# A change to a kernel

A Trainium2 kernel in raw Bass. Each change is traced through the code before it is run; then its result is given, and at the end why.

## The kernel

This version passes the check below. Lines that stand in the diff are not repeated here, as marked.

~~~python
from contextlib import ExitStack
import concourse.bass as bass
from concourse import mybir
F32 = mybir.dt.float32
F32R = mybir.dt.float32r
BF16 = mybir.dt.bfloat16
ALU = mybir.AluOpType
ACT = mybir.ActivationFunctionType
AX_X = mybir.AxisListType.X
P = 128
BANK = 512
C_CLAMP = 0.5
EPS = 1e-6
def build(nc, x, cond, bias, conv_w, cond_w, ffn_w, ffn_b, ffn_a, ffn_bm, p_scores, out):
    N, C, L = x.shape
    CO, CI, K = conv_w.shape
    G = C // CI
    OG = CO // G
    PAD = K // 2
    S = P // CI
    J = L // S
    D = cond.shape[1]
    O = ffn_w.shape[0]
    E, _, R = ffn_a.shape
    ER = E * R
    NB = 4
# ... lines 27 to 38 stand in the diff
        def sb(name, shape, dt=F32):
            return ctx.enter_context(nc.sbuf_tensor(name, shape, dt))
        def sem(name):
            return ctx.enter_context(nc.semaphore(name))
        wt_hi, wt_lo = (sb(f"wt_{h}", [P, S, O], F32R) for h in ("hi", "lo"))
        a_hi, a_lo = (sb(f"a_{h}", [P, S, ER], F32R) for h in ("hi", "lo"))
        pb_hi, pb_lo = (sb(f"pb_{h}", [P, O], F32R) for h in ("hi", "lo"))
        toep_hi, toep_lo = (sb(f"toep_{h}", [P, G, 2, P], F32R) for h in ("hi", "lo"))
        row_add = sb("row_add", [P, G, N])
# ... lines 48 to 114 stand in the diff
        def steps(engine, step):
            with engine.Fori(0, STEPS // 2 - 1) as pair:
# ... lines 117 to 126 stand in the diff
                return value if isinstance(value, int) else sp.snap(value)
            def load_w(ob):
# ... lines 129 to 137 stand in the diff
                             p_scores[e:e + 1].rearrange("(a b) -> a b", a=1).partition_broadcast(R)
# ... lines 139 to 179 stand in the diff
                store(STEPS - 2, 0, w)
            for w in range(W2):
                store(STEPS - 1, 1, w)
            for w in range(W2):
                sp.wait_ge(stored[0][w], 16 * (STEPS // 2))
                sp.wait_ge(stored[1][w], 16 * (STEPS // 2) + 16)
        @block.tensor
        def _(pe):
            def three(ps, pairs, first=True, last=True):
                for i, (lh, ll, rh, rl) in enumerate(pairs):
                    for k, (a, b) in enumerate(((lh, rh), (lh, rl), (ll, rh))):
# ... lines 191 to 253 stand in the diff
                rows, cols = slice(w * P, (w + 1) * P), slice(h * BANK, (h + 1) * BANK)
                mm = three(z_ps[:, h, :],
                           [(yT_hi[:, par, q, rows], yT_lo[:, par, q, rows],
                             wt_hi[:, q, cols], wt_lo[:, q, cols]) for q in (2 * part, 2 * part + 1)],
                           first=(part == 0), last=(part == 3))
                if part == 3:
                    mm.then_inc(z_done, 1)
            def m(f, w):
                if w == 0:
                    pe.wait_ge(u_lo_ready, f + 1)
                pe.wait_ge(m_free, W2 * f + w + 1)
                rows = slice(w * P, (w + 1) * P)
                for h in range(H):
                    cols = slice(h * BANK, (h + 1) * BANK)
                    mm = three(m_ps[:, h, :],
                               [(u_hi[:, rows], u_lo[:, rows], pb_hi[:, cols], pb_lo[:, cols])])
# ... lines 270 to 280 stand in the diff
            pe.wait_ge(small_copied, 3)
            for g in range(G):
                pe.matmul(side[:, N * g:N * (g + 1)], cw_wide[:, g, :, :].rearrange("d q o -> d (q o)"),
                          condT[:, 0:N], start=True, stop=False)
                mm = pe.matmul(side[:, N * g:N * (g + 1)],
                               bias_wide[:, g, :, :].rearrange("d q o -> d (q o)"), ones[:, :],
# ... lines 287 to 362 stand in the diff
            for w in range(W2):
                for h in range(H):
                    for part in range(4):
                        z(STEPS - 1, 1, w, h, part)
                m(STEPS - 1, w)
        @block.scalar
# ... lines 369 to 393 stand in the diff
            def square_z(f, w):
                act.wait_ge(z_biased, 4 * f + 2 * w + 2)
                act.activation(squares[:, :], zb[:, w, :], ACT.Square,
                               accum_out=ssq[:, w, 0:1]).then_inc(squared, 1)
            def square_m(f, w):
                act.wait_ge(squared, 4 * f + 2 * w + 1)
                act.wait_ge(m_done, W2 * f + w + 1)
                act.activation(squares[:, :], m_ps[:, :, :].rearrange("p h c -> p (h c)"), ACT.Square,
                               accum_out=ssq[:, w, 1:2]).then_inc(squared, 1)
            act.wait_ge(small_turned, 1)
# ... lines 404 to 448 stand in the diff
            u_high(STEPS - 1)
            for w in range(W2):
                square_z(STEPS - 1, w)
                square_m(STEPS - 1, w)
        @block.vector
# ... lines 454 to 493 stand in the diff
            def z_bias(f, w, h):
                dve.wait_ge(z_done, 4 * f + 2 * w + h + 1)
                cols = slice(h * BANK, (h + 1) * BANK)
                dve.tensor_tensor(zb[:, w, cols], z_ps[:, h, :], b_rows[:, cols],
                                  ALU.add).then_inc(z_biased, 1)
                dve.wait_ge(z_biased, 4 * f + 2 * w + h + 1)
                dve.sem_inc(z_free, 1)
            def finish(f, par, w):
                tile = W2 * f + w
                dve.wait_ge(norms_ready, tile + 1)
                dve.tensor_scalar(den[:, w:w + 1], norms[:, w, 1:2], EPS, 1 / C_CLAMP,
                                  ALU.add, ALU.mult).then_inc(gamma_steps, 1)
                dve.wait_ge(gamma_steps, 3 * tile + 1)
                dve.reciprocal(rden[:, w:w + 1], den[:, w:w + 1]).then_inc(gamma_steps, 1)
                dve.wait_ge(gamma_steps, 3 * tile + 2)
                dve.tensor_scalar(gamma[:, w:w + 1], norms[:, w, 0:1], rden[:, w:w + 1], 1.0,
                                  ALU.mult, ALU.min).then_inc(gamma_steps, 1)
                dve.wait_ge(gamma_steps, 3 * tile + 3)
                dve.wait_ge(x_added, tile + 1)
                dve.scalar_tensor_tensor(x_keep[:, par, w, :], m_ps[:, :, :].rearrange("p h c -> p (h c)"),
                                         gamma[:, w:w + 1], x_keep[:, par, w, :],
                                         ALU.mult, ALU.add).then_inc(out_ready, 1)
                dve.wait_ge(out_ready, tile + 1)
# ... lines 517 to 531 stand in the diff
                            .to_broadcast([1, G, S, OG])).then_inc(small_copied, 1)
            dve.wait_ge(small_copied, 2)
            dve.tensor_copy(cw_wide[:, :, :, :],
                            condT[:, N:N + CO].rearrange("d (g o) -> d g o", g=G).unsqueeze(2)
                            .to_broadcast([D, G, S, OG])).then_inc(small_copied, 1)
# ... lines 537 to 556 stand in the diff
                dst = (slice(None), slice(4 * h, 4 * h + 4), slice(ob * P, (ob + 1) * P))
                rest(wt_lo[dst], w_banks[k % 4].rearrange("p (q o) -> p q o", q=4),
# ... lines 559 to 604 stand in the diff
            u_low(STEPS - 1)
            for w in range(W2):
                for h in range(H):
                    z_bias(STEPS - 1, w, h)
                finish(STEPS - 1, 1, w)
        @block.gpsimd
        def _(pool):
            def add_x(f, par, w):
                pool.wait_ge(z_biased, 4 * f + 2 * w + 2)
                pool.tensor_tensor(x_keep[:, par, w, :], x_keep[:, par, w, :], zb[:, w, :],
                                   ALU.add).then_inc(x_added, 1)
            def roots(f, w):
                pool.wait_ge(squared, 4 * f + 2 * w + 2)
                pool.tensor_tensor(norms[:, w, :], ssq[:, w, :], half[:, :], ALU.pow).then_inc(norms_ready, 1)
            pool.memset(ident[:, :], 0.0).then_inc(ident_zero, 1)
# ... lines 620 to 625 stand in the diff
                    t = pair * 2 + (2 - par)
                    for w in range(W2):
                        add_x(t - 1, 1 - par, w)
                        roots(t - 1, w)
            for f, par in ((STEPS - 2, 0), (STEPS - 1, 1)):
                for w in range(W2):
                    add_x(f, par, w)
                    roots(f, w)
_INS = ["x", "cond_128", "fside_S_0", "L0_cond_weight", "L0_cond_c_weight", "L0_ffn_W", "L0_ffn_b",
        "L0_ffn_A", "L0_ffn_B", "L0_ffn_p_scores"]
def kernel(**inputs):
    import numpy as np
    import concourse.bacc as bacc
    from concourse.bass_utils import run_bass_kernel_spmd
    nc = bacc.Bacc("TRN2", target_bir_lowering=False, num_devices=1)
    arrays, args = {}, []
    for name in _INS:
        a = np.ascontiguousarray(inputs[name])
        arrays[f"in_{name}"] = a
        args.append(nc.dram_tensor(f"in_{name}", a.shape, mybir.dt.from_np(a.dtype), kind="ExternalInput").ap())
    shape = inputs["x"].shape
    out = nc.dram_tensor("out", shape, F32, kind="ExternalOutput").ap()
    build(nc, *args, out)
    r = run_bass_kernel_spmd(nc, [arrays], core_ids=[0])
    return r.results[0]["out"]
~~~

## The check

Each version is built for the chip and then run in the instruction-level simulator with its race detector on. The run must end, and the outputs must be finite and agree with the reference within bounds. A version can fail by a data race, a semaphore race, a deadlock, NaN or inf, wrong values, a read of memory that it has not written, or a refusal by the build. The simulator fills memory that was never written with NaN and refuses most reads of bytes that still belong to an earlier tile.

## Change 1, to the kernel above

~~~diff
--- before.py
+++ after.py
@@ -27,12 +27,15 @@
     W2 = NB * C // P
     NT = NB // W2
     STEPS = N // NB
-    XP = L + 2 * PAD
+    XP = L + PAD
     JE = J + 2
     OB = O // P
     H = O // BANK
     SLOTS = 2 * S + S - 1
-    assert J == P and OG * S == P and ER == P and S == 2 * PAD and H == 2 and G == NB == 4
+    Q0 = S // 4
+    JB = J // 32
+    KT = JB * Q0
+    assert KT == S and J == P and OG * S == P and ER == P and S == 2 * PAD and H == 2 and G == NB == 4
     x_tiles = x.rearrange("(t w n) c l -> (t w) (n c) l", w=W2, n=NT)
     out_tiles = out.rearrange("(t w n) c l -> (t w) (n c) l", w=W2, n=NT)
     with ExitStack() as ctx:
@@ -48,67 +51,69 @@
         b_rows = sb("b_rows", [P, O])
         x_in = sb("x_in", [P, W2, XP])
         x_keep = sb("x_keep", [P, 2, W2, L])
-        xT = sb("xT", [P, NB * G, S, CI])
-        xs_hi, xs_lo = (sb(f"xs_{h}", [P, G, NB, JE], F32R) for h in ("hi", "lo"))
-        y = sb("y", [P, G, NB, J])
-        yT_hi, yT_lo = (sb(f"yT_{h}", [P, 2, S, W2 * P], F32R) for h in ("hi", "lo"))
+        xq = sb("xq", [P, W2 * L])
+        xe = sb("xe", [P, W2 * L])
+        xs_hi, xs_lo = (sb(f"xs_{h}", [P, NB, G, JE], F32R) for h in ("hi", "lo"))
+        y = sb("y", [P, 2, NB, J])
+        yt = sb("yt", [P, 2, NB, J])
+        yT_hi, yT_lo = (sb(f"yT_{h}", [P, 2, KT, W2 * P], F32R) for h in ("hi", "lo"))
         u_hi, u_lo = (sb(f"u_{h}", [P, W2 * P], F32R) for h in ("hi", "lo"))
         zb = sb("zb", [P, W2, O])
         squares = sb("squares", [P, O], BF16)
         ident = sb("ident", [P, P])
-        same_i = sb("same_i", [P, CI])
-        same_ng = sb("same_ng", [P, P // CI])
-        edge_l = sb("edge_l", [P, W2, S, CI])
         half = sb("half", [P, 2])
         ssq = sb("ssq", [P, W2, 2])
         norms = sb("norms", [P, W2, 2])
         den = sb("den", [P, W2])
         rden = sb("rden", [P, W2])
         gamma = sb("gamma", [P, W2])
-        shifts = zb[0:CI, :, :].rearrange("p w c -> p (w c)")[:, 0:SLOTS * CO].rearrange(
-            "p (m o) -> p m o", o=CO)
-        conv_nat = sb("conv_nat", [CO, CI * K])
-        cond_nat = sb("cond_nat", [N, D])
-        cond_w_nat = sb("cond_w_nat", [CO, D])
         condT = sb("condT", [D, N + CO])
-        cw_wide = y[:, 2, :, :].rearrange("p (g a) j -> p g (a j)", g=G).rearrange("p g (q o) -> p g q o", q=S)
-        bias_wide = y[0:1, 3, :, :].rearrange("p (g a) j -> p g (a j)", g=G).rearrange(
-            "p g (q o) -> p g q o", q=S)
         bias_nat = sb("bias_nat", [1, CO])
         ones = sb("ones", [1, N])
         p_col = sb("p_col", [P, 1])
-        a_nat = sb("a_nat", [P, E, S * R])
-        toep_nat = y[:, 0:2, :, :].rearrange("p c n j -> p c (n j)")
+        w_sorted = sb("w_sorted", [P, 2, KT // 2, P])
+        shifts = x_keep[0:CI, 0, :, :].rearrange("p w l -> p (w l)")[:, 0:SLOTS * CO].rearrange(
+            "p (m o) -> p m o", o=CO)
+        rest_of_keep = x_keep[:, 0, :, :].rearrange("p w l -> p (w l)")[:, SLOTS * CO:]
+        conv_nat = rest_of_keep[0:CO, 0:CI * K]
+        cond_nat = rest_of_keep[0:N, CI * K:CI * K + D]
+        cond_w_nat = rest_of_keep[0:CO, CI * K + D:CI * K + 2 * D]
+        toep_nat = y[:, :, :, :].rearrange("p c n j -> p c (n j)")
+        wide = yt[:, :, :, :].rearrange("p b n j -> p b (n j)").rearrange("p b (g q o) -> p b g q o", g=G, q=S)
+        cw_wide, bias_wide = wide[:, 0, :, :, :], wide[0:1, 1, :, :, :]
         w_slots = [x_keep[:, 1, 0, :], x_keep[:, 1, 1, :], zb[:, 0, :], zb[:, 1, :]]
-        b_nat = sb("b_nat", [P, O])
+        a_nat = w_slots[0].rearrange("p (e q r) -> p e q r", e=E, q=S)
+        a_wide = w_slots[2].rearrange("p (q e r) -> p q e r", e=E, q=S)
+        a_sorted = w_slots[3].rearrange("p (k x) -> p k x", k=KT)
+        b_nat = w_slots[1]
         z_ps = ctx.enter_context(nc.psum_tensor("z_ps", [P, H, BANK], F32))
         m_ps = ctx.enter_context(nc.psum_tensor("m_ps", [P, H, BANK], F32))
-        ring = [ctx.enter_context(nc.psum_tensor(f"ring{i}", [P, BANK], F32)) for i in range(3)]
+        conv_ps = [ctx.enter_context(nc.psum_tensor(f"conv_ps{i}", [P, BANK], F32)) for i in range(3)]
         side = ctx.enter_context(nc.psum_tensor("side", [P, BANK], F32))
         w_banks = [z_ps[:, 0, :], z_ps[:, 1, :], m_ps[:, 0, :], m_ps[:, 1, :]]
         small_loaded, b_rows_loaded = sem("small_loaded"), sem("b_rows_loaded")
-        a_loaded, b_loaded = sem("a_loaded"), sem("b_loaded")
+        a_loaded, b_loaded, a_exchanged = sem("a_loaded"), sem("b_loaded"), sem("a_exchanged")
         w_loaded = [sem(f"w_loaded{i}") for i in range(len(w_slots))]
-        ident_zero, ident_ready, masks_ready = sem("ident_zero"), sem("ident_ready"), sem("masks_ready")
+        ident_zero, ident_ready = sem("ident_zero"), sem("ident_ready")
         consts_set, pads_zero = sem("consts_set"), sem("pads_zero")
         small_turned, small_copied = sem("small_turned"), sem("small_copied")
         shifts_ready, toep_loaded = sem("shifts_ready"), sem("toep_loaded")
         row_add_sum, toep_hi_ready, toep_ready = sem("row_add_sum"), sem("toep_hi_ready"), sem("toep_ready")
-        w_turned, w_hi_ready, w_ready = sem("w_turned"), sem("w_hi_ready"), sem("w_ready")
-        a_hi_ready, pb_scaled, pb_hi_ready, ab_ready = (
-            sem(s) for s in ("a_hi_ready", "pb_scaled", "pb_hi_ready", "ab_ready"))
-        t1_done, t2_done, edge_done, conv_done, t3_done = (
-            sem(s) for s in ("t1_done", "t2_done", "edge_done", "conv_done", "t3_done"))
-        u_done, z_done, m_done = sem("u_done"), sem("z_done"), sem("m_done")
-        t1_copied, t2_hi, edge_hi, t3_hi, u_hi_ready = (
-            sem(s) for s in ("t1_copied", "t2_hi", "edge_hi", "t3_hi", "u_hi_ready"))
-        squared = sem("squared")
-        edge_l_ready, t2_lo, edge_lo, conv_biased, t3_lo, u_lo_ready = (
-            sem(s) for s in ("edge_l_ready", "t2_lo", "edge_lo", "conv_biased", "t3_lo", "u_lo_ready"))
+        w_sorted_ready, w_turned, w_hi_ready, w_ready = (
+            sem(s) for s in ("w_sorted_ready", "w_turned", "w_hi_ready", "w_ready"))
+        a_widened, a_hi_ready, pb_scaled, pb_hi_ready, ab_ready = (
+            sem(s) for s in ("a_widened", "a_hi_ready", "pb_scaled", "pb_hi_ready", "ab_ready"))
+        conv_done, u_done, z_done, m_done = sem("conv_done"), sem("u_done"), sem("z_done"), sem("m_done")
+        x_edge_hi, x_hi_ready, y_hi_ready, u_hi_ready, squared = (
+            sem(s) for s in ("x_edge_hi", "x_hi_ready", "y_hi_ready", "u_hi_ready", "squared"))
+        x_ended, x_turned, x_back, x_edge_lo, x_cleared = (
+            sem(s) for s in ("x_ended", "x_turned", "x_back", "x_edge_lo", "x_cleared"))
+        x_kept, x_lo_ready, conv_biased, y_turned, y_lo_ready, u_lo_ready = (
+            sem(s) for s in ("x_kept", "x_lo_ready", "conv_biased", "y_turned", "y_lo_ready", "u_lo_ready"))
         z_biased, gamma_steps, out_ready = sem("z_biased"), sem("gamma_steps"), sem("out_ready")
         z_free, m_free = sem("z_free"), sem("m_free")
-        x_kept = sem("x_kept")
         x_added, norms_ready = sem("x_added"), sem("norms_ready")
+        exchanged = sem("exchanged")
         x_loaded = [sem(f"x_loaded{w}") for w in range(W2)]
         stored = [[sem(f"stored{s}{w}") for w in range(W2)] for s in range(2)]
         block = ctx.enter_context(nc.Block())
@@ -117,10 +122,24 @@
                 step(pair * 2 + 1, 1, pair + 1)
                 step(pair * 2 + 2, 0, pair + 1)
             step(STEPS - 1, 1, STEPS // 2)
+        def lower(v):
+            return v[0:P // 2]
+        def x_half(g0):
+            return xq[:, :].rearrange("p (a jb g0 jf) -> p a g0 jb jf", jb=JB, g0=2, jf=32)[:, :, g0, :, :]
+        x_column0 = lower(xq[:, :].rearrange("p (a jb g0 jf) -> p a g0 jb jf", jb=JB, g0=2, jf=32)[:, :, :, 0, 0])
+        def xs_parts(v, g0):
+            return v[:, :, :, 0:J].rearrange("p n (gp g0) (jb jf) -> p (n gp) g0 jb jf", g0=2, jf=32)[:, :, g0, :, :]
+        def xs_last(v):
+            return lower(v[:, :, :, J].rearrange("p n (gp g0) -> p (n gp) g0", g0=2))
+        def toep_part(c, q0):
+            hi, lo = (v[:, :, c, :].rearrange("p g (qq q0 o) -> p g qq q0 o", qq=4, q0=Q0)[:, :, :, q0, :]
+                      for v in (toep_hi, toep_lo))
+            nat = toep_nat[:, c, :].rearrange("p (q0 qq g o) -> p q0 g qq o", q0=Q0, qq=4, g=G)
+            return hi, lo, nat[:, q0, :, :, :]
         @block.sync
         def _(sp):
             def load_x(tile, w):
-                sp.dma_start(x_in[:, w, PAD:PAD + L],
+                sp.dma_start(x_in[:, w, PAD:XP],
                              x_tiles[bass.ds(tile, 1), :, :].rearrange("a p l -> (a p) l")
                              ).then_inc(x_loaded[w], 16)
             def snapped(value):
@@ -129,9 +148,9 @@
                 sp.dma_start(w_slots[ob % 4], ffn_w[ob * P:(ob + 1) * P, :]).then_inc(w_loaded[ob % 4], 16)
             for w in range(W2):
                 sp.sem_inc(stored[1][w], 16)
-            sp.dma_start(conv_nat[:, :], conv_w.rearrange("o i k -> o (i k)")).then_inc(small_loaded, 16)
-            sp.dma_start(cond_nat[:, :], cond).then_inc(small_loaded, 16)
-            sp.dma_start(cond_w_nat[:, :], cond_w).then_inc(small_loaded, 16)
+            sp.dma_start(conv_nat, conv_w.rearrange("o i k -> o (i k)")).then_inc(small_loaded, 16)
+            sp.dma_start(cond_nat, cond).then_inc(small_loaded, 16)
+            sp.dma_start(cond_w_nat, cond_w).then_inc(small_loaded, 16)
             sp.dma_start(bias_nat[:, :], bias.rearrange("(a o) -> a o", a=1)).then_inc(small_loaded, 16)
             for e in range(E):
                 sp.dma_start(p_col[e * R:(e + 1) * R, :],
@@ -139,41 +158,64 @@
                              ).then_inc(small_loaded, 16)
             for w in range(W2):
                 load_x(w, w)
+            def load_next(t, w):
+                tile, turned, kept = (snapped(v) for v in (W2 * t + W2 + w, 4 * t + 2 * w + 2, W2 * t + w + 1))
+                sp.wait_ge(x_turned, turned)
+                sp.wait_ge(x_kept, kept)
+                load_x(tile, w)
+            def exchange(t):
+                first = isinstance(t, int) and t == 0
+                turned, free = (snapped(v) for v in (4 * t + 4, t))
+                sp.wait_ge(x_turned, turned)
+                if not first:
+                    sp.wait_ge(x_back, free)
+                for a in range(4):
+                    for b in range(4):
+                        src = xq[32 * a:32 * a + 32, :].rearrange("p (w b x) -> p w b x", w=W2, b=4)
+                        dst = xe[32 * b:32 * b + 32, :].rearrange("p (w a x) -> p w a x", w=W2, a=4)
+                        sp.dma_start(dst[:, :, a, :], src[:, :, b, :]).then_inc(exchanged, 16)
             for ob in range(2):
                 load_w(ob)
-            sp.dma_start(a_nat[:, :, :], ffn_a.rearrange("e (j q) r -> j e (q r)", q=S)).then_inc(a_loaded, 16)
-            sp.dma_start(b_nat[:, :], ffn_bm.rearrange("e r o -> (e r) o")).then_inc(b_loaded, 16)
-            sp.dma_start(b_rows[:, :], ffn_b.rearrange("(a o) -> a o", a=1).partition_broadcast(P)
-                         ).then_inc(b_rows_loaded, 16)
             sp.wait_ge(shifts_ready, 3)
             for s in range(S):
                 for c in range(2):
                     m = 2 * S - 1 - S * c - s
                     sp.dma_start(toep_nat[s * CI:(s + 1) * CI, c, :],
                                  shifts[:, m:m + S, :].rearrange("i m o -> i (m o)")).then_inc(toep_loaded, 16)
-            sp.wait_ge(toep_loaded, 16 * 2 * S)
             for ob in range(2, 4):
                 load_w(ob)
+            exchange(0)
+            for w in range(W2):
+                load_next(0, w)
             for ob in range(4, OB):
-                sp.wait_ge(w_turned, 2 * (ob - 4) + 2)
+                sp.wait_ge(w_sorted_ready, 2 * (ob - 3))
                 load_w(ob)
-            def load_next(t):
-                for w in range(W2):
-                    tile, read, used = (snapped(v) for v in (W2 * t + W2 + w, 4 * t + 2 * w + 2, W2 * t + w + 1))
-                    sp.wait_ge(t1_done, read)
-                    sp.wait_ge(edge_l_ready, used)
-                    sp.wait_ge(x_kept, used)
-                    load_x(tile, w)
+            sp.dma_start(b_rows[:, :], ffn_b.rearrange("(a o) -> a o", a=1).partition_broadcast(P)
+                         ).then_inc(b_rows_loaded, 16)
+            sp.wait_ge(w_sorted_ready, 10)
+            sp.dma_start(a_nat, ffn_a.rearrange("e (j q) r -> j e q r", q=S)).then_inc(a_loaded, 16)
+            sp.wait_ge(w_sorted_ready, 12)
+            sp.dma_start(b_nat, ffn_bm.rearrange("e r o -> (e r) o")).then_inc(b_loaded, 16)
+            sp.wait_ge(a_widened, 1)
+            sp.wait_ge(w_sorted_ready, 2 * OB)
+            for jb in range(JB):
+                for q in range(S):
+                    q0, qq = divmod(q, 4)
+                    sp.dma_start(a_sorted[32 * qq:32 * qq + 32, jb * Q0 + q0, :],
+                                 a_wide[32 * jb:32 * jb + 32, q, :, :].rearrange("p e r -> p (e r)")
+                                 ).then_inc(a_exchanged, 16)
             def store(f, par, w):
                 tile, whole = (snapped(v) for v in (W2 * f + w, W2 * f + w + 1))
                 sp.wait_ge(out_ready, whole)
                 sp.dma_start(out_tiles[bass.ds(tile, 1), :, :].rearrange("a p l -> (a p) l"),
                              x_keep[:, par, w, :]).then_inc(stored[par][w], 16)
-            load_next(0)
+            exchange(1)
             with sp.Fori(0, STEPS // 2 - 1) as pair:
                 for par in (1, 0):
                     t = pair * 2 + (2 - par)
-                    load_next(t)
+                    for w in range(W2):
+                        load_next(t, w)
+                    exchange(t + 1)
                     for w in range(W2):
                         store(t - 1, 1 - par, w)
             for w in range(W2):
@@ -191,63 +233,23 @@
                         mm = pe.matmul(ps, a, b, start=(first and i == 0 and k == 0),
                                        stop=(last and i == len(pairs) - 1 and k == 2))
                 return mm
-            def ring_free(use, t):
-                if use >= 3:
-                    kind, n = divmod(use - 3, 4)
-                    pe.wait_ge((t1_copied, t2_lo, conv_biased, t3_lo)[kind], 4 * t + n + 1)
-                elif not (isinstance(t, int) and t == 0):
-                    pe.wait_ge(t3_lo, 4 * t - 4 + (4, 2, 3)[use])
-            def t1(t, k):
-                w, half_s = divmod(k, 2)
-                bank = ring[k % 3]
-                if half_s == 0:
-                    pe.wait_ge(x_loaded[w], 16 * t + 16)
-                ring_free(k, t)
-                for a in range(4):
-                    s = 4 * half_s + a
-                    tr = pe.transpose(bank[:, a * P:(a + 1) * P], x_in[:, w, s:s + S * (J - 1) + 1:S],
-                                      ident[:, :])
-                tr.then_inc(t1_done, 1)
-            def t2(t, n):
-                bank = ring[(4 + n) % 3]
-                pe.wait_ge(t1_copied, 4 * t + 2 * (n // NT) + 2)
-                ring_free(4 + n, t)
-                for g in range(G):
-                    tr = pe.transpose(bank[:, g * P:(g + 1) * P],
-                                      xT[:, n * G + g, :, :].rearrange("p s i -> p (s i)"), ident[:, :])
-                tr.then_inc(t2_done, 1)
-            def edge(t):
-                pe.wait_ge(edge_l_ready, W2 * t + W2)
-                if not (isinstance(t, int) and t == 0):
-                    pe.wait_ge(u_lo_ready, t)
-                for w in range(W2):
-                    mm = pe.matmul(side[:, 256 + 8 * w:256 + 8 * w + 8],
-                                   edge_l[:, w, :, :].rearrange("p s i -> p (s i)"), same_ng[:, :],
-                                   start=True, stop=True)
-                mm.then_inc(edge_done, 1)
             def conv(t, g):
-                bank = ring[(8 + g) % 3]
+                first = isinstance(t, int) and t == 0
                 if g == 0:
-                    pe.wait_ge(t2_lo, 4 * t + 4)
-                    pe.wait_ge(edge_lo, t + 1)
-                ring_free(8 + g, t)
-                three(bank[:, :].rearrange("p (n j) -> p n j", n=NB),
+                    pe.wait_ge(x_lo_ready, W2 * t + W2)
+                if g == 3:
+                    pe.wait_ge(conv_biased, 4 * t + 1)
+                elif not first:
+                    pe.wait_ge(conv_biased, 4 * t - 4 + (4, 2, 3)[g])
+                three(conv_ps[g % 3][:, :].rearrange("p (n j) -> p n j", n=NB),
                       [(toep_hi[:, g, c, :], toep_lo[:, g, c, :],
-                        xs_hi[:, g, :, c:c + J], xs_lo[:, g, :, c:c + J]) for c in range(2)]
+                        xs_hi[:, :, g, c:c + J], xs_lo[:, :, g, c:c + J]) for c in range(2)]
                       ).then_inc(conv_done, 1)
-            def t3(t, g):
-                bank = ring[(12 + g) % 3]
-                pe.wait_ge(conv_biased, 4 * t + g + 1)
-                ring_free(12 + g, t)
-                for n in range(NB):
-                    tr = pe.transpose(bank[:, n * P:(n + 1) * P], y[:, g, n, :], ident[:, :])
-                tr.then_inc(t3_done, 1)
             def u(f, par):
-                pe.wait_ge(t3_lo, 4 * f + 4)
-                pe.wait_ge(edge_lo, f + 1)
+                pe.wait_ge(y_lo_ready, 4 * f + 4)
                 three(side[:, 0:W2 * P],
                       [(a_hi[:, q, :], a_lo[:, q, :], yT_hi[:, par, q, :], yT_lo[:, par, q, :])
-                       for q in range(S)]).then_inc(u_done, 1)
+                       for q in range(KT)]).then_inc(u_done, 1)
             def z(f, par, w, h, part):
                 if part == 0:
                     pe.wait_ge(z_free, 4 * f + 2 * w + h + 1)
@@ -270,11 +272,11 @@
                 mm.then_inc(m_done, 1)
             pe.wait_ge(ident_ready, 1)
             pe.wait_ge(small_loaded, 16 * (4 + E))
-            pe.transpose(side[:, 0:N], cond_nat[:, :], ident[0:N, 0:N])
-            pe.transpose(side[:, N:N + CO], cond_w_nat[:, :], ident[0:CO, 0:CO]).then_inc(small_turned, 1)
-            taps = conv_nat[:, :].rearrange("o (i k) -> o k i", k=K)
+            pe.transpose(side[:, 0:N], cond_nat, ident[0:N, 0:N])
+            pe.transpose(side[:, N:N + CO], cond_w_nat, ident[0:CO, 0:CO]).then_inc(small_turned, 1)
+            taps = conv_nat.rearrange("o (i k) -> o k i", k=K)
             for slot in range(K):
-                bank, at = ring[slot // 8], slot % 8
+                bank, at = conv_ps[slot // 8], slot % 8
                 mm = pe.matmul(bank[0:CI, at * CO:(at + 1) * CO], taps[:, K - 1 - slot, :],
                                ident[0:CO, 0:CO], start=True, stop=True)
             mm.then_inc(small_turned, 1)
@@ -287,76 +289,44 @@
                                start=False, stop=True)
             mm.then_inc(row_add_sum, 1)
             pe.wait_ge(shifts_ready, 3)
-            pe.wait_ge(pads_zero, 1)
-            for k in range(4):
-                t1(0, k)
-            for n in range(NB):
-                t2(0, n)
-            pe.wait_ge(masks_ready, 1)
-            edge(0)
-            def turn_w(ob, h):
-                k = 2 * ob + h
-                if h == 0:
-                    pe.wait_ge(w_loaded[ob % 4], 16 * (ob // 4 + 1))
+            def turn_w(k):
+                pe.wait_ge(w_sorted_ready, k + 1)
                 if k >= 4:
                     pe.wait_ge(w_ready, k - 3)
                 for a in range(4):
-                    q = 4 * h + a
-                    tr = pe.transpose(w_banks[k % 4][:, a * P:(a + 1) * P],
-                                      w_slots[ob % 4][:, q:q + S * (J - 1) + 1:S], ident[:, :])
+                    tr = pe.transpose(w_banks[k % 4][:, a * P:(a + 1) * P], w_sorted[:, k % 2, a, :],
+                                      ident[:, :])
                 tr.then_inc(w_turned, 1)
-            for ob in range(2):
-                for h in range(2):
-                    turn_w(ob, h)
-            pe.wait_ge(toep_ready, 2)
+            for k in range(4):
+                turn_w(k)
+            pe.wait_ge(toep_ready, 1)
             for g in range(G):
                 conv(0, g)
-                turn_w(2 + g // 2, g % 2)
-            for g in range(G):
-                t3(0, g)
-                turn_w(4 + g // 2, g % 2)
-            for ob in range(6, OB):
-                for h in range(2):
-                    turn_w(ob, h)
+                turn_w(4 + 2 * g)
+                turn_w(5 + 2 * g)
+            for k in range(12, 2 * OB):
+                turn_w(k)
             pe.wait_ge(w_ready, 2 * OB)
             pe.wait_ge(ab_ready, 2)
             def step(t, par, turn):
                 f, fp = t - 1, 1 - par
-                t1(t, 0)
-                t1(t, 1)
                 u(f, fp)
-                z(f, fp, 0, 0, 0)
-                t1(t, 2)
-                z(f, fp, 0, 0, 1)
-                t1(t, 3)
-                z(f, fp, 0, 0, 2)
-                t2(t, 0)
-                z(f, fp, 0, 0, 3)
-                t2(t, 1)
-                z(f, fp, 0, 1, 0)
-                t2(t, 2)
-                z(f, fp, 0, 1, 1)
-                t2(t, 3)
-                edge(t)
-                z(f, fp, 0, 1, 2)
+                for part in range(4):
+                    z(f, fp, 0, 0, part)
+                for part in range(3):
+                    z(f, fp, 0, 1, part)
+                conv(t, 0)
                 z(f, fp, 0, 1, 3)
-                conv(t, 0)
                 m(f, 0)
                 conv(t, 1)
                 z(f, fp, 1, 0, 0)
                 conv(t, 2)
                 z(f, fp, 1, 0, 1)
                 conv(t, 3)
-                z(f, fp, 1, 0, 2)
-                t3(t, 0)
-                z(f, fp, 1, 0, 3)
-                t3(t, 1)
-                z(f, fp, 1, 1, 0)
-                t3(t, 2)
-                z(f, fp, 1, 1, 1)
-                t3(t, 3)
-                z(f, fp, 1, 1, 2)
-                z(f, fp, 1, 1, 3)
+                for part in range(2, 4):
+                    z(f, fp, 1, 0, part)
+                for part in range(4):
+                    z(f, fp, 1, 1, part)
                 m(f, 1)
             steps(pe, step)
             u(STEPS - 1, 1)
@@ -369,25 +339,19 @@
         def _(act):
             def copy(dst, src):
                 return act.activation(dst, src, ACT.Copy)
-            def t1_copy(t, k):
-                act.wait_ge(t1_done, 4 * t + k + 1)
-                w, half_s = divmod(k, 2)
-                tile = xT[:, NT * G * w:NT * G * (w + 1), 4 * half_s:4 * half_s + 4, :]
-                copy(tile.rearrange("p a s i -> p s a i"),
-                     ring[k % 3][:, :].rearrange("p (s a i) -> p s a i", s=4, i=CI)).then_inc(t1_copied, 1)
-            def t2_high(t, n):
-                act.wait_ge(t2_done, 4 * t + n + 1)
-                copy(xs_hi[:, :, n, 0:J],
-                     ring[(4 + n) % 3][:, :].rearrange("p (g j) -> p g j", g=G)).then_inc(t2_hi, 1)
-            def edge_high(t):
-                act.wait_ge(edge_done, t + 1)
-                copy(xs_hi[:, :, :, J].rearrange("p g n -> p n g"),
-                     side[:, 256:272].rearrange("p (n g) -> p n g", n=NB)).then_inc(edge_hi, 1)
-            def t3_high(t, par, g):
-                act.wait_ge(t3_done, 4 * t + g + 1)
-                yv = yT_hi[:, par, :, :].rearrange("p q (n g o) -> p g n q o", n=NB, g=G)
+            def x_edge_high(t):
+                act.wait_ge(x_back, t + 1)
+                if not (isinstance(t, int) and t == 0):
+                    act.wait_ge(conv_done, 4 * t)
+                copy(xs_last(xs_hi), x_column0).then_inc(x_edge_hi, 1)
+            def x_high(t, g0):
+                act.wait_ge(x_cleared, t + 1)
+                copy(xs_parts(xs_hi, g0), x_half(g0)).then_inc(x_hi_ready, 1)
+            def y_high(t, par, g):
+                act.wait_ge(y_turned, 4 * t + g + 1)
+                yv = yT_hi[:, par, :, :].rearrange("p k (n g o) -> p g n k o", n=NB, g=G)
                 copy(yv[:, g, :, :, :],
-                     ring[(12 + g) % 3][:, :].rearrange("p (n q o) -> p n q o", n=NB, q=S)).then_inc(t3_hi, 1)
+                     yt[:, g % 2, :, :].rearrange("p n (k o) -> p n k o", k=KT)).then_inc(y_hi_ready, 1)
             def u_high(f):
                 act.wait_ge(u_done, f + 1)
                 copy(u_hi[:, :], side[:, 0:W2 * P]).then_inc(u_hi_ready, 1)
@@ -404,45 +368,42 @@
             copy(condT[:, :], side[0:D, 0:N + CO]).then_inc(small_copied, 1)
             act.wait_ge(row_add_sum, 1)
             copy(row_add[:, :, :], side[:, 0:G * N].rearrange("p (g n) -> p g n", g=G)).then_inc(shifts_ready, 1)
-            for k in range(4):
-                t1_copy(0, k)
-            for n in range(NB):
-                t2_high(0, n)
-            edge_high(0)
             def w_high(k):
                 ob, h = divmod(k, 2)
                 act.wait_ge(w_turned, k + 1)
                 copy(wt_hi[:, 4 * h:4 * h + 4, ob * P:(ob + 1) * P],
                      w_banks[k % 4].rearrange("p (q o) -> p q o", q=4)).then_inc(w_hi_ready, 1)
             act.wait_ge(toep_loaded, 16 * 2 * S)
-            for c in range(2):
-                copy(toep_hi[:, :, c, :].rearrange("p g (q o) -> p g q o", q=S),
-                     toep_nat[:, c, :].rearrange("p (q g o) -> p g q o", q=S, g=G)).then_inc(toep_hi_ready, 1)
-            for k in range(2 * OB - 4):
-                if k >= 8:
-                    t3_high(0, 0, k - 8)
+            for c, q0 in ((c, q0) for c in range(2) for q0 in range(Q0)):
+                hi, _, nat = toep_part(c, q0)
+                last = copy(hi, nat)
+            last.then_inc(toep_hi_ready, 1)
+            x_edge_high(0)
+            for g0 in range(2):
+                x_high(0, g0)
+            for k in range(4):
                 w_high(k)
-            for k in range(2 * OB - 4, 2 * OB):
+            for g in range(G):
+                w_high(4 + 2 * g)
+                y_high(0, 0, g)
+                w_high(5 + 2 * g)
+            for k in range(12, 2 * OB):
                 w_high(k)
-            act.wait_ge(a_loaded, 16)
-            copy(a_hi[:, :, :].rearrange("p q (e r) -> p q e r", e=E),
-                 a_nat[:, :, :].rearrange("p e (q r) -> p q e r", q=S)).then_inc(a_hi_ready, 1)
             act.wait_ge(pb_scaled, 1)
-            copy(pb_hi[:, :], b_nat[:, :]).then_inc(pb_hi_ready, 1)
+            copy(pb_hi[:, :], b_nat).then_inc(pb_hi_ready, 1)
+            act.wait_ge(a_exchanged, 16 * S * JB)
+            copy(a_hi[:, :, :], a_sorted).then_inc(a_hi_ready, 1)
             def step(t, par, turn):
                 f = t - 1
-                t1_copy(t, 0)
-                t1_copy(t, 1)
+                x_edge_high(t)
+                x_high(t, 0)
                 u_high(f)
-                t1_copy(t, 2)
-                t1_copy(t, 3)
-                for n in range(NB):
-                    t2_high(t, n)
-                edge_high(t)
+                x_high(t, 1)
                 square_z(f, 0)
+                y_high(t, par, 0)
                 square_m(f, 0)
-                for g in range(G):
-                    t3_high(t, par, g)
+                for g in range(1, G):
+                    y_high(t, par, g)
                 square_z(f, 1)
                 square_m(f, 1)
             steps(act, step)
@@ -454,40 +415,56 @@
         def _(dve):
             def rest(dst, whole, high):
                 return dve.tensor_tensor(dst, whole, high.bitcast(F32), ALU.subtract)
-            def edge_left(t, w):
-                if not (isinstance(t, int) and t == 0):
-                    dve.wait_ge(edge_done, t)
-                dve.wait_ge(x_loaded[w], 16 * t + 16)
-                dve.tensor_tensor(edge_l[:, w, :, :],
-                                  x_in[:, w, L:L + S].unsqueeze(2).to_broadcast([P, S, CI]),
-                                  same_i[:, :].unsqueeze(1).to_broadcast([P, S, CI]),
-                                  ALU.mult).then_inc(edge_l_ready, 1)
             def keep_x(t, par, w, stores):
                 dve.wait_ge(x_loaded[w], 16 * t + 16)
                 if stores is not None:
                     dve.wait_ge(stored[par][w], 16 * stores)
-                dve.tensor_copy(x_keep[:, par, w, :], x_in[:, w, PAD:PAD + L]).then_inc(x_kept, 1)
-            def t2_low(t, n):
-                dve.wait_ge(t2_hi, 4 * t + n + 1)
-                rest(xs_lo[:, :, n, 0:J], ring[(4 + n) % 3][:, :].rearrange("p (g j) -> p g j", g=G),
-                     xs_hi[:, :, n, 0:J]).then_inc(t2_lo, 1)
-            def edge_low(t):
-                dve.wait_ge(edge_hi, t + 1)
-                rest(xs_lo[:, :, :, J].rearrange("p g n -> p n g"),
-                     side[:, 256:272].rearrange("p (n g) -> p n g", n=NB),
-                     xs_hi[:, :, :, J].rearrange("p g n -> p n g")).then_inc(edge_lo, 1)
+                dve.tensor_copy(x_keep[:, par, w, :], x_in[:, w, PAD:XP]).then_inc(x_kept, 1)
+            def turn_x(t):
+                first = isinstance(t, int) and t == 0
+                for w in range(W2):
+                    dve.wait_ge(x_loaded[w], 16 * t + 16)
+                dve.tensor_copy(x_in[:, :, 0:PAD], x_in[:, :, L:XP]).then_inc(x_ended, 1)
+                dve.wait_ge(x_ended, t + 1)
+                if not first:
+                    dve.wait_ge(x_lo_ready, 2 * t)
+                for w in range(W2):
+                    rows = x_in[:, w, 0:L].rearrange("p (jb jf sp s0) -> p s0 sp jb jf", jf=32, sp=4, s0=2)
+                    turned = xq[:, w * L:(w + 1) * L].rearrange("p (b g0 s0 i) -> p s0 b g0 i", g0=2, s0=2, i=CI)
+                    for s0 in range(2):
+                        dve.transpose(turned[:, s0, :, :, :], rows[:, s0, :, :, :]).then_inc(x_turned, 1)
+            def turn_back(t):
+                dve.wait_ge(exchanged, 256 * t + 256)
+                dve.transpose(xq[:, :], xe[:, :]).then_inc(x_back, 1)
+            def x_edge_low(t):
+                dve.wait_ge(x_edge_hi, t + 1)
+                rest(xs_last(xs_lo), x_column0, xs_last(xs_hi)).then_inc(x_edge_lo, 1)
+                dve.wait_ge(x_edge_lo, t + 1)
+                dve.memset(x_column0, 0.0).then_inc(x_cleared, 1)
+            def x_low(t, g0):
+                dve.wait_ge(x_hi_ready, 2 * t + g0 + 1)
+                rest(xs_parts(xs_lo, g0), x_half(g0), xs_parts(xs_hi, g0)).then_inc(x_lo_ready, 1)
             def conv_bias(t, g):
+                first = isinstance(t, int) and t == 0
                 dve.wait_ge(conv_done, 4 * t + g + 1)
-                dve.tensor_tensor(y[:, g, :, :],
-                                  ring[(8 + g) % 3][:, :].rearrange("p (n j) -> p n j", n=NB),
+                if not first or g >= 2:
+                    dve.wait_ge(y_turned, 4 * t + g - 1)
+                dve.tensor_tensor(y[:, g % 2, :, :],
+                                  conv_ps[g % 3][:, :].rearrange("p (n j) -> p n j", n=NB),
                                   row_add[:, g, bass.ds(t * NB, NB)].unsqueeze(2).to_broadcast([P, NB, J]),
                                   ALU.add).then_inc(conv_biased, 1)
-            def t3_low(t, par, g):
-                dve.wait_ge(t3_hi, 4 * t + g + 1)
-                lo, hi = (v[:, par, :, :].rearrange("p q (n g o) -> p g n q o", n=NB, g=G)[:, g, :, :, :]
+            def turn_y(t, g):
+                first = isinstance(t, int) and t == 0
+                dve.wait_ge(conv_biased, 4 * t + g + 1)
+                if not first or g >= 2:
+                    dve.wait_ge(y_lo_ready, 4 * t + g - 1)
+                dve.transpose(yt[:, g % 2, :, :].rearrange("p n j -> p (n j)"),
+                              y[:, g % 2, :, :].rearrange("p n j -> p (n j)")).then_inc(y_turned, 1)
+            def y_low(t, par, g):
+                dve.wait_ge(y_hi_ready, 4 * t + g + 1)
+                lo, hi = (v[:, par, :, :].rearrange("p k (n g o) -> p g n k o", n=NB, g=G)[:, g, :, :, :]
                           for v in (yT_lo, yT_hi))
-                rest(lo, ring[(12 + g) % 3][:, :].rearrange("p (n q o) -> p n q o", n=NB, q=S),
-                     hi).then_inc(t3_lo, 1)
+                rest(lo, yt[:, g % 2, :, :].rearrange("p n (k o) -> p n k o", k=KT), hi).then_inc(y_lo_ready, 1)
             def u_low(f):
                 dve.wait_ge(u_hi_ready, f + 1)
                 rest(u_lo[:, :], side[:, 0:W2 * P], u_hi[:, :]).then_inc(u_lo_ready, 1)
@@ -517,15 +494,12 @@
                 dve.sem_inc(m_free, 1)
             dve.sem_inc(z_free, 2)
             dve.sem_inc(m_free, 1)
-            dve.memset(x_in[:, :, 0:PAD], 0.0)
-            dve.memset(x_in[:, :, PAD + L:XP], 0.0)
+            dve.memset(xs_hi[P // 2:P, :, :, J].bitcast(F32), 0.0)
+            dve.memset(xs_lo[P // 2:P, :, :, J].bitcast(F32), 0.0)
             dve.memset(half[:, :], 0.5)
             dve.memset(ones[:, :], 1.0).then_inc(pads_zero, 1)
-            dve.memset(shifts[:, :, :], 0.0).then_inc(consts_set, 1)
-            dve.wait_ge(ident_ready, 1)
-            dve.tensor_reduce(same_i[:, :], ident[:, :].rearrange("p (a i) -> p i a", i=CI), AX_X, ALU.add)
-            dve.tensor_reduce(same_ng[:, :], ident[:, :].rearrange("p (a i) -> p a i", i=CI), AX_X,
-                              ALU.add).then_inc(masks_ready, 1)
+            dve.memset(shifts, 0.0).then_inc(consts_set, 1)
+            turn_x(0)
             dve.wait_ge(small_loaded, 16 * (4 + E))
             dve.tensor_copy(bias_wide[:, :, :, :],
                             bias_nat[:, :].rearrange("a (g o) -> a g o", g=G).unsqueeze(2)
@@ -537,20 +511,20 @@
             dve.wait_ge(small_turned, 2)
             dve.wait_ge(consts_set, 1)
             dve.tensor_copy(shifts[:, S - 1:2 * S - 1, :],
-                            ring[0][0:CI, :].rearrange("p (s o) -> p s o", s=8)).then_inc(shifts_ready, 1)
-            dve.tensor_copy(shifts[:, 2 * S - 1, :], ring[1][0:CI, 0:CO]).then_inc(shifts_ready, 1)
-            dve.wait_ge(masks_ready, 1)
-            for w in range(W2):
-                edge_left(0, w)
+                            conv_ps[0][0:CI, :].rearrange("p (s o) -> p s o", s=8)).then_inc(shifts_ready, 1)
+            dve.tensor_copy(shifts[:, 2 * S - 1, :], conv_ps[1][0:CI, 0:CO]).then_inc(shifts_ready, 1)
+            turn_back(0)
+            dve.wait_ge(toep_hi_ready, 1)
+            for c, q0 in ((c, q0) for c in range(2) for q0 in range(Q0)):
+                hi, lo, nat = toep_part(c, q0)
+                last = rest(lo, nat, hi)
+            last.then_inc(toep_ready, 1)
+            for w in range(W2):
                 keep_x(0, 0, w, None)
-            for n in range(NB):
-                t2_low(0, n)
-            edge_low(0)
-            for c in range(2):
-                dve.wait_ge(toep_hi_ready, c + 1)
-                rest(toep_lo[:, :, c, :].rearrange("p g (q o) -> p g q o", q=S),
-                     toep_nat[:, c, :].rearrange("p (q g o) -> p g q o", q=S, g=G),
-                     toep_hi[:, :, c, :].rearrange("p g (q o) -> p g q o", q=S)).then_inc(toep_ready, 1)
+            x_edge_low(0)
+            for g0 in range(2):
+                x_low(0, g0)
+            turn_x(1)
             def w_low(k):
                 ob, h = divmod(k, 2)
                 dve.wait_ge(w_hi_ready, k + 1)
@@ -559,46 +533,49 @@
                      wt_hi[dst]).then_inc(w_ready, 1)
             for k in range(4):
                 w_low(k)
-            dve.wait_ge(toep_ready, 2)
+            dve.wait_ge(toep_ready, 1)
             for g in range(G):
                 conv_bias(0, g)
-                w_low(4 + g)
-            for g in range(G):
-                t3_low(0, 0, g)
-                w_low(8 + g)
+                turn_y(0, g)
+                w_low(4 + 2 * g)
+                y_low(0, 0, g)
+                w_low(5 + 2 * g)
             for k in range(12, 2 * OB):
                 w_low(k)
+            dve.wait_ge(b_loaded, 16)
+            dve.tensor_scalar(b_nat, b_nat, p_col[:, :], None, ALU.mult).then_inc(pb_scaled, 1)
+            dve.wait_ge(pb_hi_ready, 1)
+            rest(pb_lo[:, :], b_nat, pb_hi[:, :]).then_inc(ab_ready, 1)
             dve.wait_ge(a_hi_ready, 1)
-            rest(a_lo[:, :, :].rearrange("p q (e r) -> p q e r", e=E),
-                 a_nat[:, :, :].rearrange("p e (q r) -> p q e r", q=S),
-                 a_hi[:, :, :].rearrange("p q (e r) -> p q e r", e=E)).then_inc(ab_ready, 1)
-            dve.wait_ge(b_loaded, 16)
-            dve.tensor_scalar(b_nat[:, :], b_nat[:, :], p_col[:, :], None, ALU.mult).then_inc(pb_scaled, 1)
-            dve.wait_ge(pb_hi_ready, 1)
-            rest(pb_lo[:, :], b_nat[:, :], pb_hi[:, :]).then_inc(ab_ready, 1)
+            rest(a_lo[:, :, :], a_sorted, a_hi[:, :, :]).then_inc(ab_ready, 1)
             dve.wait_ge(b_rows_loaded, 16)
             def step(t, par, turn):
                 f = t - 1
-                edge_left(t, 0)
+                turn_back(t)
                 keep_x(t, par, 0, turn)
+                x_edge_low(t)
+                keep_x(t, par, 1, turn)
+                x_low(t, 0)
                 u_low(f)
-                edge_left(t, 1)
-                t2_low(t, 0)
-                keep_x(t, par, 1, turn)
+                x_low(t, 1)
                 z_bias(f, 0, 0)
-                for n in range(1, NB):
-                    t2_low(t, n)
-                edge_low(t)
+                if not (isinstance(t, int) and t == STEPS - 1):
+                    turn_x(t + 1)
+                conv_bias(t, 0)
+                turn_y(t, 0)
                 z_bias(f, 0, 1)
-                conv_bias(t, 0)
+                y_low(t, par, 0)
                 conv_bias(t, 1)
+                turn_y(t, 1)
+                y_low(t, par, 1)
                 conv_bias(t, 2)
+                turn_y(t, 2)
+                y_low(t, par, 2)
+                conv_bias(t, 3)
+                turn_y(t, 3)
+                y_low(t, par, 3)
                 finish(f, 1 - par, 0)
-                conv_bias(t, 3)
-                t3_low(t, par, 0)
                 z_bias(f, 1, 0)
-                for g in range(1, G):
-                    t3_low(t, par, g)
                 z_bias(f, 1, 1)
                 finish(f, 1 - par, 1)
             steps(dve, step)
@@ -620,6 +597,22 @@
             pool.wait_ge(ident_zero, 1)
             pool.affine_select(out=ident[:, :], in_=ident[:, :], compare_op=ALU.not_equal, fill=1.0, base=0,
                                pattern=[[-1, P]], channel_multiplier=1).then_inc(ident_ready, 1)
+            for k in range(2 * OB):
+                ob, h = divmod(k, 2)
+                if h == 0:
+                    pool.wait_ge(w_loaded[ob % 4], 16 * (ob // 4 + 1))
+                if k >= 2:
+                    pool.wait_ge(w_turned, k - 1)
+                for a in range(2):
+                    jb = 2 * h + a
+                    part = w_slots[ob % 4][:, jb * 32 * S:(jb + 1) * 32 * S].rearrange("p (jf q) -> p q jf", q=S)
+                    dst = w_sorted[:, k % 2, a * Q0:(a + 1) * Q0, :].rearrange("p k (qq jf) -> p (k qq) jf", qq=4)
+                    last = pool.tensor_copy(dst, part)
+                last.then_inc(w_sorted_ready, 1)
+                if k == 13:
+                    pool.wait_ge(a_loaded, 16)
+                    pool.wait_ge(w_sorted_ready, 14)
+                    pool.tensor_copy(a_wide, a_nat.rearrange("p e q r -> p q e r")).then_inc(a_widened, 1)
             pool.wait_ge(pads_zero, 1)
             with pool.Fori(0, STEPS // 2 - 1) as pair:
                 for par in (1, 0):
~~~

### Trace

1. The diff, hunk by hunk.
   - Constants: `XP = L + PAD`, `Q0`, `JB`, `KT`.
   - Buffers: `xT`, `edge_l`, masks and separate `a_nat`/`b_nat` go; `xq`, `xe`, `yt`, `w_sorted` come; `y` is halved; `shifts`, `conv_nat`, `cond_nat` move into `x_keep[:, 0]`. PSUM `ring` becomes `conv_ps`. Semaphores are renamed and added.
   - Views: `x_half`, `x_column0`, `xs_parts`, `xs_last`, `toep_part`.
   - sync: `exchange`, new `load_next`, `a_exchanged`, new load order.
   - tensor: `t1`, `t2`, `t3`, `edge` removed; `turn_w` reads `w_sorted`.
   - scalar: `x_edge_high`, `x_high`, `y_high`.
   - vector: `turn_x`, `turn_back`, `x_edge_low`, `x_low`, `turn_y`, `y_low`.
   - gpsimd: the sorting loop and `a_wide`.

2. Sizes. The asserts and slices give C=64, CI=16, S=8, J=128, L=1024, PAD=4, K=9, W2=2, NT=2, O=1024, OB=8, ER=128. `Q0`=2, `JB`=4, `KT`=8, so `KT == S` holds. `SLOTS*CO`=1472; `cw_wide` against `condT` requires D=128, so the tail ends at 1472+144+256=1872, inside 2048.

3. SBUF bytes per partition. wt 65536, a 8192, pb 8192, toep 8192, b_rows 4096, x_in 8224, x_keep 16384, xq+xe 16384, xs 16640, y+yt 8192, yT 32768, u 2048, zb 8192, squares 2048, ident 512, w_sorted 4096, small statistics 64, bias_nat 256, p_col 4: 210020. Those depending on N are row_add 16N, condT 4N+256 and ones 4N. At N=64 this is 211812; at N=128 it is 213348. The Trainium skill's SBUF page gives about 208 KiB (212992) usable. N does not stand in the printed lines. Growth over the passing version is 1344 bytes, so this fits unless N is near 128. It stays an open risk.

4. Does the x path place the right samples? `turn_x` sends partition 32a+16g0+i, column 256jb+8jf+2sp+s0, to `xq` partition 32a+jf, column 256sp+64jb+32g0+16s0+i. `exchange` swaps a with sp. `turn_back` gives partition 32sp+16s0+i = 16s+i and column 1024w+256a+64jb+32g0+jf. `x_half` splits `(a jb g0 jf)` with a=(n,gp), and `xs_parts` has `(n gp) g0 jb jf`. They match.

5. Is the padding right? `x_in[:, :, 0:PAD]` receives the last four samples, so column j=0 for s<4 (partitions 0..63) holds x[L-4+s], precisely what index J needs. `xs_last` takes it, then `dve.memset(x_column0, 0.0)` makes the left pad. Upper partitions at J are zeroed once by the memsets on `xs_hi` and `xs_lo`; no later write touches them.

6. Do y, W and A agree on the contraction order? `toep_part` puts q=4q0+qq at output 32qq+16q0+o. `row_add` depends on o only, and o remains the low 16. `turn_y` gives `yt` partition 32qq+jf, column 128n+32jb+16q0+o, so k=2jb+q0. The pool copy with jb=2h+a writes block 2a+q0 and columns 32qq+jf; `w_high` puts it at 4h+2a+q0=2jb+q0. `a_sorted[32qq.., jb*Q0+q0]` comes from `a_wide[32jb.., q]`. All three agree.

7. xq and xe reuse. `turn_x(t)` waits `x_lo_ready` 2t, the last `x_low(t-1)`. `exchange(t)` waits `x_turned` 4t+4 and `x_back` t. `turn_back(t)` waits `exchanged` 256t+256: 16 DMAs of 16. No DMA of t+1 can add early, since it needs `x_back` t+1. t=0 needs 256, t=1 512, and t=STEPS-1 is issued in the last loop trip.

8. x_in reuse. The load for t+1 waits `x_turned` 4t+2w+2 and `x_kept` 2t+w+1. The pad copy reads both tiles before either transpose, and `x_ended` is waited. The pad columns are rewritten only after both `x_loaded` waits, which follow `x_turned` 4t+4. Ordered.

9. xs reuse. `x_edge_high` waits `conv_done` 4t; `x_edge_low`, `x_cleared` and `x_high` descend from it. `x_low` reads the cleared column after `x_hi_ready`, which ACT reached through `x_cleared`, so the same-engine read-after-write has a semaphore.

10. y, yt, conv_ps. `conv_bias(t,g)` waits `y_turned` 4t+g-1, the turn two uses ago; `turn_y` waits `y_lo_ready` 4t+g-1, likewise. For t=1, g=0 both are 3, group 2 of t=0. Bank 0 for g=3 waits `conv_biased` 4t+1; g=0,1,2 wait 4t, 4t-2, 4t-1. Correct. `yT[par]` is rewritten after `conv_done` 4t+1, which PE reaches after all z of t-2.

11. Removed PE waits. `side` in `u(f)` is safe because `m(f-1,0)` waited `u_lo_ready` f. `ones` is covered by `small_copied` 3, whose DVE copies follow the memset.

12. Aliases. `keep_x(0)` overwrites `shifts` after `toep_hi_ready`, itself after all `toep_loaded`. `yt` is written after the chain `row_add_sum`, `shifts_ready`, `toep_loaded`. `a_nat` waits 10 sorts (ob 4), `b_nat` 12 (ob 5), `a_wide` 14 (ob 6), `a_sorted` 16 (ob 7). `w_sorted[k%2]` waits `w_turned` k-1. DVE enters step 1 after `a_hi_ready`, so Pool, the DMAs and ACT are done with `x_keep[:, 1]` and `zb`.

13. Deadlock in setup? SP `load_next(0)` waits for `keep_x(0)`; DVE reaches it after `turn_back(0)`, and `exchange(0)` is issued first. `turn_x(1)` needs those loads, not later W loads. PE `turn_w(10)` needs `w_ready` 7, supplied at g=1 by `w_low(6)`. No cycle.

14. Deadlock in step t? DVE `turn_x(t+1)` needs `load_next(t)`, whose SP predecessors are stores of t-2, released by DVE step t-1. PE `conv(t,0)` needs `x_lo_ready` 2t+2, given before `z_bias(f,0,0)`. `z_bias(f,0,1)` needs z part 3, issued after that conv. ACT `y_high(t,1)` follows `square_m(f,0)`, whose `m(f,0)` needs only `m_free` 2f+1. At STEPS-1 `turn_x` is skipped. It runs through.

15. Operand legality. `dve.transpose` takes a [P,4,4,32] input and a [P,16,2,16] output: equal counts, at most three free dims. The skill states that DVE transposes in 32×32 blocks, SBUF to SBUF, which is the use here; it does not say whether differing free shapes are accepted. The float32r `xs` columns are memset through a float32 view; zero is exact, though a builder check cannot be excluded. No DMA or GpSimd touches PSUM.

16. Weighing. No race, hang or wrong index follows from the lines. Residual risk is a build refusal, by space or by transpose/float32r rules. The riskiest new access is `turn_x` rewriting `xq`, closed by `dve.wait_ge(x_lo_ready, 2 * t)`. The forecast is a pass.

Verdict before the run: it passes the check (chance of passing: 75 in 100).

### Result

The version passed the check.

## Why change 1 passed

A near version failed with a data race:

~~~text
RaceCondition: Single-core race (core 0)
WRITE(zb) without proper synchronization with prior op READ(zb) which is Pool instruction #32, but this WRITE is only synchronized with Pool instructions through #31.
Prior Instruction I-2058 :  PL TensorCopy wait:S[w_turned]>=11 out=[dt.float32@w_sorted_set:[[1024, 128], [1, 256]]] in=[dt.float32@zb_set:[[2048, 128], [1, 8], [8, 32]]] 
Current Instruction I-2064 :  PL TensorCopy wait:S[a_loaded]>=16 out=[dt.float32@zb_set:[[2048, 128], [1, 1024]]] in=[dt.float32@x_keep_set+2048:[[4096, 128], [16, 8], [128, 8], [1, 16]]]  update:S[a_widened]++1
~~~

From that version to this one:

~~~diff
--- before.py
+++ after.py
@@ -612,4 +612,5 @@
                 if k == 13:
                     pool.wait_ge(a_loaded, 16)
+                    pool.wait_ge(w_sorted_ready, 14)
                     pool.tensor_copy(a_wide, a_nat.rearrange("p e q r -> p q e r")).then_inc(a_widened, 1)
             pool.wait_ge(pads_zero, 1)
~~~

`a_wide` is `w_slots[2]`, that is `zb[:, 0, :]`, where W block ob = 6 also lies. Pool sorts that block at k = 12 and 13, then overwrites it with `pool.tensor_copy(a_wide, ...)`. In the near version the newest ordering on that path was `pool.wait_ge(w_turned, k - 1)`, which is 12 at k = 13. It proves the sorts through k = 11 only, because `turn_w(11)` waits for `w_sorted_ready` 12. `a_loaded` adds less: its DMA waits for 10 sorts.

The message names the next copy. I-2058 waits for `w_turned` 11, so it is the first copy of k = 12; it reads `zb` in the 8 by 32 pattern. I-2064 writes 1024 elements of `zb`, synchronised through Pool #31 while the read is #32.

`pool.wait_ge(w_sorted_ready, 14)` closes this. The increment sits on the last copy of each k, and 14 means that k = 0 to 13 are done. The deciding rule comes from the message: the checker does not accept Pool program order for a write after a read.

The Trainium skill's GPSIMD page says that a core starts the next instruction after its own share, and warns where different cores touch the bytes. Both copies start at partition 0, so each core likely meets only its own partitions. Neither version's chip behaviour was run.

The trace in hindsight. The forecast was right. Step 12 decided the point that the near version got wrong: "`a_wide` 14 (ob 6)" is the required count, though it does not say that Pool order alone would be refused. The last step names `xq` as the riskiest access instead; that one is ordered as stated.

Step 14 is false in "needs only `m_free` 2f+1": `m(f, 0)` also has `pe.wait_ge(u_lo_ready, f + 1)`. No cycle follows, since `u_low(f)` comes before `z_bias(f, 0, 0)` on the vector queue.

The byte sum 210020 and the growth of 1344 recount correctly. N rested on unprinted shapes. The pass settles space for the tested N, and that the build accepts the transpose views and the float32 memset of `xs`.

To carry over. When a Pool copy is made to overwrite a buffer that earlier Pool copies read, look for a wait on those copies' own completion count, and compute how far any wait on another engine's semaphore really reaches.
